# A change to a kernel

A Trainium2 kernel in raw Bass. Each change is traced through the code before it is run; then its result is given, and at the end why.

## The inputs

The reference program's inputs, by name, type and shape:

~~~text
x: float32 [256, 512]
src: int32 [8192]
dst: int32 [8192]
L0_gnn_W: float32 [512, 512]
L0_gnn_b: float32 [512]
L0_gnn_diffusion_weights: float32 [4]
L0_mix_w_qkv: float32 [1536, 512]
L0_mix_w_out: float32 [512, 512]
L0_mix_gamma: float32 [512]
L0_ffn_w_gating: float32 [512, 16]
L0_ffn_w1: float32 [16, 512, 64]
L0_ffn_w2: float32 [16, 64, 512]
L1_gnn_W1: float32 [512, 512]
L1_gnn_a_src1: float32 [8, 64]
L1_gnn_a_dst1: float32 [8, 64]
L1_gnn_b1: float32 [512]
L1_gnn_g1: float32 [512]
L1_gnn_beta1: float32 [512]
L1_gnn_W2: float32 [512, 512]
L1_gnn_a_src2: float32 [1, 512]
L1_gnn_a_dst2: float32 [1, 512]
L1_gnn_b2: float32 [512]
L1_gnn_g2: float32 [512]
L1_gnn_beta2: float32 [512]
L1_mix_W_qkv: float32 [512, 1536]
L1_mix_W_out: float32 [512, 512]
L1_mix_b_out: float32 [512]
L1_ffn_Wr: float32 [512, 8]
L1_ffn_br: float32 [8]
L1_ffn_W1: float32 [8, 512, 64]
L1_ffn_b1: float32 [8, 64]
L1_ffn_W2: float32 [8, 64, 512]
L1_ffn_b2: float32 [8, 512]
~~~

## The kernel

This version passes the check below. Parts that the changes do not touch are left out, as marked.

~~~python
import concourse.bass as bass
from concourse import mybir
from contextlib import ExitStack
def gps_two_layers(nc, A, out):
    f32, bf16, f32r = mybir.dt.float32, mybir.dt.bfloat16, mybir.dt.float32r
    i32, u32 = mybir.dt.int32, mybir.dt.uint32
    ALU, ACT, AX = mybir.AluOpType, mybir.ActivationFunctionType, mybir.AxisListType
    P = 128
    N, D = A["x"].shape
    T = N // P
    C = D // P
    EDGES = A["src"].shape[0]
    ET = EDGES // P
    H, HD = 8, 64
    STEPS = A["diffusion"].shape[0] - 1
    EXPERTS = (16, 8)
# ... lines 17 to 19 left out
    EPS, GATE_EPS = 1e-5, 1e-9
    SLOPE = 0.2
    BIG = 3.0e38
# ... lines 23 to 26 left out
    with ctx:
        def sb(name, shape, dt=f32):
            return ctx.enter_context(nc.sbuf_tensor(name, shape, dt))
        def sem(name):
            return ctx.enter_context(nc.semaphore(name))
# ... lines 32 to 66 left out
        row = {n: rows[:, i, :] for i, n in enumerate(row_names)}
        diffusion = sb("diffusion", [P, STEPS + 1])
# ... lines 69 to 74 left out
        ident = sb("ident", [P, P])
        ones = sb("ones", [P, P])
        before = sb("before", [P, P])
        pick = sb("pick", [2 * H, 2 * H, P], f32r)
        spread = sb("spread", [EXPERTS[0], 8, 2, FF], f32r)
        headmask = sb("headmask", [P, C, H])
        iota_bf = sb("iota_bf", [P, N], bf16)
        iota_f = sb("iota_f", [P, EXPERTS[0]])
        minus_half = sb("minus_half", [P, T])
# ... lines 84 to 86 left out
        xa = sb("xa", [P, T, D])
        xb = sb("xb", [P, T, D])
        xn = sb("xn", [P, T, D])
        xT = sb("xT", [P, C, N])
        q = sb("q", [P, T, D])
        v = sb("v", [P, T, D])
        with nc.sbuf_tensor("xT_lo", [P, C, N], f32r) as xT_lo:
            pass
        ek = sb("ek", [P, T, D])
# ... lines 96 to 100 left out
        ctxbd = sb("ctxbd", [P, C, P])
        hr = sb("hr", [P, T, D])
        sums_i = hr[:, 0, :].bitcast(i32).rearrange("p (g n) -> p g n", g=2)
        sums = hr[:, 1, :].rearrange("p (g n) -> p g n", g=2)
        steps = sb("steps", [P, N + 1])
# ... lines 106 to 126 stand in the diff
        al = sb("al", [P, T, 2 * H])
        rows_hi = sb("rows_hi", [EXPERTS[0], 2, N], f32r)
        rows_lo = sb("rows_lo", [EXPERTS[0], 2, N], f32r)
        alT_hi, alT_lo = rows_hi[:, 1, :], rows_lo[:, 1, :]
# ... lines 131 to 135 left out
        junk = [g[:, :, :].rearrange("p t (a n) -> p (t a) n", a=2) for g in (g_a, g_b)]
        attblk = sb("attblk", [P, C, 2 * H])
        stats = sb("stats", [P, T, 6])
        mv = sb("mv", [P, T, 2])
        veps = sb("veps", [P, T])
        rstd = sb("rstd", [P, T])
        kmax = sb("kmax", [P, C])
        ksum = sb("ksum", [P, C])
# ... lines 144 to 151 stand in the diff
        prob = sb("prob", [P, T, E0])
        prob2 = sb("prob2", [P, T, E0])
        peak, total = sb("peak", [P, T]), sb("total", [P, T])
        weight, flag = sb("weight", [P, T, 2]), sb("flag", [P, T, 2])
# ... lines 156 to 162 left out
        bank = [ctx.enter_context(nc.psum_tensor(f"bank{i}", [P, 512], f32)) for i in range(8)]
        x_in, edges_in, small_in, b_down_in = [sem("x_in0"), sem("x_in1")], sem("edges_in"), sem("small_in"), sem("b_down_in")
        raw_in = [sem(f"raw_in{i}") for i in range(RAWS)]
        b_down_ready = sem("b_down_ready")
        consts, iota_ready, iota_bf_ready = sem("consts"), sem("iota_ready"), sem("iota_bf_ready")
        var_ready, rstd_ready, xn_ready = sem("var_ready"), sem("rstd_ready"), sem("xn_ready")
        xT_full, xT_ready = sem("xT_full"), [sem("xT_ready0"), sem("xT_ready1")]
        k_full, kmax_ready, ekT_ready, ek_full, ek_ready = (sem(n) for n in
            ["k_full", "kmax_ready", "ekT_ready", "ek_full", "ek_ready"])
        q_full, q_shifted, q_exp, q_ready, qT_full, qT_ready = (sem(n) for n in
            ["q_full", "q_shifted", "q_exp", "q_ready", "qT_full", "qT_ready"])
        v_full, v_ready, ctx_full, ctx_ready = (sem(n) for n in
            ["v_full", "v_ready", "ctx_full", "ctx_ready"])
        yT_full, yT_ready, o_full, mix_ready = (sem(n) for n in
            ["yT_full", "yT_ready", "o_full", "mix_ready"])
# ... lines 178 to 185 stand in the diff
            ["gate_ready", "gateT_full", "gateT_rounded", "gateT_ready", "spread_full"])
        up_full, up_ready, gated, down_full = (sem(n) for n in
            ["up_full", "up_ready", "gated", "down_full"])
        wa_full, wa_ready, al_full, al_ready, alT_full, alT_rounded, alT_ready = (sem(n) for n in
            ["wa_full", "wa_ready", "al_full", "al_ready", "alT_full", "alT_rounded", "alT_ready"])
        src_full, max_ready, mT_full, mT_rounded, mT_ready, hx_full, hx_ready = (sem(n) for n in
            ["src_full", "max_ready", "mT_full", "mT_rounded", "mT_ready", "hx_full", "hx_ready"])
        dst_full, z_ready, max_full, shifted, exp_ready, weight_ready = (sem(n) for n in
            ["dst_full", "z_ready", "max_full", "shifted", "exp_ready", "weight_ready"])
        agg_full, y_ready, elu_exp, out_ready, stored = (sem(n) for n in
            ["agg_full", "y_ready", "elu_exp", "out_ready", "stored"])
        degree_ready = sem("degree_ready")
        kinv_ready, sign_loaded = sem("kinv_ready"), sem("sign_loaded")
        xn_less_one, sum_full = sem("xn_less_one"), sem("sum_full")
        w_high, w_low = sem("w_high"), sem("w_low")
        xT_high, xT_low = sem("xT_high"), sem("xT_low")
        dve_step, pool_step = sem("dve_step"), sem("pool_step")
        xT_read = {1: (h_full, 2), 2: (up_full, 4), 3: (v_full, 4), 4: (hx_full, 4)}
        last_read = {"k0": (k_full, 2), "q0": (q_full, 2), "v0": (v_full, 2), "gnn0": (h_full, 2),
                     "out0": (o_full, 2), "w1t": (wa_full, 1), "w2t": (wa_full, 3),
                     "up0": (up_full, 4), "down0": (down_full, 2), "gat1": (hx_full, 2),
                     "k1": (k_full, 4), "q1": (q_full, 4), "v1": (v_full, 4), "out1": (o_full, 4),
# ... lines 208 to 214 left out
        def _(sp):
            for t in range(T):
                sp.dma_start(xa[:, t, :], A["x"][t * P:(t + 1) * P, :]).then_inc(x_in[t], 16)
# ... lines 218 to 223 left out
            sp.dma_start(b_down1, A["b_down1"]).then_inc(b_down_in, 16)
            sp.dma_start(w_gate[:, :, :], A["gate"]).then_inc(small_in, 16)
            sp.dma_start(diffusion[:, :], A["diffusion"].partition_broadcast(P)).then_inc(small_in, 16)
            for n in row_names:
                sp.dma_start(row[n], A[n].partition_broadcast(P)).then_inc(small_in, 16)
# ... lines 229 to 237 left out
            for t in range(T):
                sp.wait_ge(out_ready, t + 1)
                sp.dma_start(out[t * P:(t + 1) * P, :], xa[:, t, :]).then_inc(stored, 16)
# ... lines 241 to 243 left out
        def _(pool):
# ... lines 245 to 253 left out
            then(nc.gpsimd.memset(minus_half[:, :], -0.5))
            then(nc.gpsimd.memset(ident[:, :], 0.0))
            fill(ident[:, :], 0, [[-1, P]], 1)
            nc.gpsimd.memset(ctxbd[:, :, :], 0.0).then_inc(consts, 1)
            def roots(i):
                for t in range(T):
                    pool.wait_ge(var_ready, T * i + t + 1)
                    nc.gpsimd.tensor_tensor(rstd[:, t:t + 1], veps[:, t:t + 1], minus_half[:, t:t + 1], ALU.pow)\
                        .then_inc(rstd_ready, 1)
            roots(0)
# ... lines 264 to 271 left out
            fill(headmask[0:64, :, :], 0, [[2, C], [-1, H]], 0)
            fill(headmask[64:128, :, :], 1, [[2, C], [-1, H]], 0)
            pool.wait_ge(small_in, SMALLS)
            for a in range(2):
# ... lines 276 to 282 stand in the diff
            nc.gpsimd.tensor_scalar(xn[:, :, :], xn[:, :, :], -1.0, None, ALU.add).then_inc(xn_less_one, 1)
            roots(4)
            roots(5)
            roots(6)
        @block.scalar
        def _(act):
            def copy(dst, src):
                return nc.scalar.activation(dst, src, ACT.Copy)
            def xT_part(i, b):
                act.wait_ge(xT_full, T * i + 1)
                if i:
                    act.wait_ge(*xT_read[i])
                copy(xT[:, :, 0:P], bank[b][:, :].rearrange("p (c n) -> p c n", c=C)).then_inc(xT_ready[0], 1)
# ... lines 296 to 306 left out
            def mix_v(L, banks, tiles=range(T)):
                for t in tiles:
# ... lines 309 to 311 left out
                    copy(v[:, t, :], bank[banks[t]][:, :]).then_inc(v_ready, 1)
            def yT_part(L, banks, parts=range(2)):
                for j in parts:
                    act.wait_ge(yT_full, 2 * L + j + 1)
                    if L:
                        act.wait_ge(o_full, 2)
                    copy(yT[:, 2 * j:2 * j + 2, :], bank[banks[j]][:, :].rearrange("p (c n) -> p c n", c=2))\
                        .then_inc(yT_ready, 1)
            def gate_exp(L):
                act.wait_ge(shift_ready, L + 1)
                nc.scalar.activation(prob[:, :, 0:EXPERTS[L]], lg[:, :, 0:EXPERTS[L]], ACT.Exp)\
                    .then_inc(gexp_ready, 1)
            def elu(g, tiles=range(T)):
# ... lines 325 to 335 stand in the diff
            def steps_part(j0, j1):
                for j in range(j0 + 1, j1, 2):
                    if j >= RING:
                        act.wait_ge(onehot_used, j - RING + 1)
                    nc.scalar.activation(onehot[:, j % RING, P:P + N], iota_bf[:, :], ACT.Sign,
                                         bias=turn[:, j:j + 1]).then_inc(steps_ready, 1)
            for a, n in enumerate(("src", "dst")):
# ... lines 343 to 354 left out
            for t in range(T):
                act.wait_ge(ek_full, t + 1)
                copy(ek[:, t, :], bank[4 + t][:, :]).then_inc(ek_ready, 1)
            for j in range(2):
# ... lines 359 to 378 stand in the diff
            gate_exp(0)
            for m in range(8):
                if m == 6:
                    gateT_part(0, 6)
                act.wait_ge(up_full, m // 2 + 1)
                nc.scalar.activation(hid[:, m, :], half(m // 2, m % 2), ACT.Relu).then_inc(up_ready, 1)
            def hx_part(t):
                act.wait_ge(hx_full, t + 1)
                copy(hx[:, t, :, 0:HD], bank[2 + t][:, :].rearrange("p (h n) -> p h n", h=H)).then_inc(hx_ready, 1)
            def alT_part(g, b):
                k = (2 * H, 2)[g]
                act.wait_ge(alT_full, g + 1)
                copy(alT_hi[0:k, :], bank[b][0:k, 0:N]).then_inc(alT_rounded, 1)
# ... lines 392 to 396 left out
            def edge_logits(j):
                act.wait_ge(dst_full, j + 1)
                for s in range(T):
                    for h in range(2):
# ... lines 401 to 413 stand in the diff
                copy(xT_hi[:, :, t * P:(t + 1) * P], xT[:, :, t * P:(t + 1) * P]).then_inc(xT_high, 1)
            alT_part(0, 6)
            hx_part(0)
            act.wait_ge(al_full, 1)
            copy(al[:, :, :], bank[4][:, N:N + T * 2 * H].rearrange("p (t n) -> p t n", t=T)).then_inc(al_ready, 1)
# ... lines 419 to 422 left out
            copy(mT_hi[:, :], bank[2][0:2 * H, 0:N]).then_inc(mT_rounded, 1)
# ... lines 424 to 438 left out
            for t in range(T):
                act.wait_ge(ek_full, 2 + t + 1)
                copy(ek[:, t, :], bank[2 + t][:, :]).then_inc(ek_ready, 1)
            elu(0, (1,))
            act.wait_ge(wa_full, 3)
            copy(wa[:, 2, 2 * H:A2], bank[7][:, 2 * A2 + 2 * H:3 * A2]).then_inc(wa_ready, 1)
            xT_part(3, 0)
            act.wait_ge(kinv_ready, 1)
            for m in range(C):
                act.wait_ge(qT_full, 2 + m // 2 + 1)
                nc.scalar.activation(qT[:, m, :], half(4 + m // 2, m % 2), ACT.Copy,
                                     scale=kinv[:, m:m + 1]).then_inc(qT_ready, 1)
# ... lines 451 to 457 left out
            copy(al[:, :, 0:2], bank[7][:, N:N + T * 2].rearrange("p (t a) -> p t a", t=T))\
# ... lines 459 to 465 left out
            copy(mT_hi[0:1, :], bank[6][0:1, 0:N]).then_inc(mT_rounded, 1)
# ... lines 467 to 482 left out
        def _(dve):
            n = [0]
            V = nc.vector
            def go(ins):
                n[0] += 1
                ins.then_inc(dve_step, 1)
# ... lines 489 to 502 stand in the diff
                        settle(T - 1)
                    go(V.bn_stats(stats[:, t, :], src(t)))
                for t in range(T):
                    settle(T - 1)
                    go(V.bn_aggr(mv[:, t, :], stats[:, t, :]))
                for t in range(T):
                    settle(T - 1 - t)
                    if i:
                        dve.wait_ge(rstd_ready, T * (i - 1) + t + 1)
                    V.tensor_scalar(veps[:, t:t + 1], mv[:, t, 1:2], EPS, None, ALU.add).then_inc(var_ready, 1)
            def norm_rows(i, dst, src, t):
                dve.wait_ge(rstd_ready, T * i + t + 1)
                V.tensor_scalar(dst, src, mv[:, t, 0:1], rstd[:, t:t + 1], ALU.subtract, ALU.mult)\
                    .then_inc(xn_ready, 1)
            def xT_part(i, b):
                dve.wait_ge(xT_full, T * i + 2)
# ... lines 519 to 522 left out
            def k_max(L, parts=range(2)):
                for j in parts:
                    dve.wait_ge(k_full, 2 * L + j + 1)
                    V.tensor_reduce(kmax[:, 2 * j:2 * j + 2], bank[4 + j][:, :].rearrange("p (c n) -> p c n", c=2),
                                    AX.X, ALU.max, negate=True).then_inc(kmax_ready, 1)
            def bc(a, shape):
                return a.unsqueeze(len(a.shape)).broadcast_to(shape)
            def q_shift(L, banks):
                def src(t):
                    return bank[banks[t]][:, :].rearrange("p (h n) -> p h n", h=H)
                for t in range(T):
                    dve.wait_ge(q_full, 2 * L + t + 1)
                    go(V.tensor_reduce(qmax[:, t, :], src(t), AX.X, ALU.max))
                for t in range(T):
                    settle(T - 1 - t)
                    V.tensor_tensor(q[:, t, :].rearrange("p (h n) -> p h n", h=H), src(t),
                                    bc(qmax[:, t, :], [P, H, HD]), ALU.subtract).then_inc(q_shifted, 1)
# ... lines 540 to 552 left out
            def context(b):
                dve.wait_ge(ekT_ready, 4)
                go(V.reciprocal(kinv[:, :], ksum[:, :]))
                settle()
                dve.wait_ge(ctx_full, 1)
                dve.wait_ge(consts, 1)
                for r in range(2):
                    p0, p1 = r * HD, (r + 1) * HD
                    src = bank[b][p0:p1, :].rearrange("p (m n) -> p m n", m=C)[:, :, p0:p1]
                    V.tensor_tensor(ctxbd[p0:p1, :, p0:p1], src, bc(kinv[p0:p1, :], [HD, C, HD]), ALU.mult)\
                        .then_inc(ctx_ready, 1)
            def weight_low(w, c, slot, count):
                dve.wait_ge(w_high, count)
                V.tensor_tensor(w.low(c), w.at(c), high[slot].bitcast(f32), ALU.subtract).then_inc(w_low, 1)
            def gates(L, b, pb):
# ... lines 568 to 579 left out
                V.tensor_tensor(lgE, x, bc(peak[:, :], [P, T, E]), ALU.subtract).then_inc(shift_ready, 1)
# ... lines 581 to 703 left out
            go(V.tensor_copy(b_down_hi[:, :], b_down1))
            settle()
            V.tensor_tensor(b_down_lo[:, :], b_down1, b_down_hi[:, :].bitcast(f32), ALU.subtract)\
# ... lines 707 to 709 left out
            def counts():
# ... lines 711 to 716 left out
                go(V.tensor_tensor(sums[:, 1, :], steps[:, 1:N + 1], steps[:, 0:N], ALU.subtract))
# ... lines 718 to 724 left out
                go(V.scalar_tensor_tensor(far[:, :, :], count[:, :, :], FIELD, sums, ALU.mult, ALU.add))
                V.tensor_tensor(countT[:, 1, :], count[:, 0, :], count[:, 1, :], ALU.add).then_inc(countT_ready, 1)
                settle()
                V.tensor_tensor(countT[:, 0, :], far[:, 0, :], far[:, 1, :], ALU.add).then_inc(countT_ready, 1)
            counts()
            dve.wait_ge(small_in, SMALLS)
            dve.wait_ge(countT_ready, 2)
# ... lines 732 to 742 stand in the diff
                                      far[:, :, :], ALU.min, ALU.max))
            settle()
# ... lines 745 to 814 stand in the diff
                    sl = m[:, t, t * P:(t + 1) * P]
                    go(V.tensor_tensor(sl, sl, ident[:, :], ALU.add))
            settle()
            go(V.tensor_scalar(far[:, :, :], count[:, :, :], 0.0, -FAR, ALU.is_equal, ALU.mult))
            for c in range(C):
                weight_low(Weight("gat1"), c, c, 0 + c + 1)
            for c in range(C):
                weight_low(Weight("q1"), c, 4 + c, 4 + c + 1)
# ... lines 823 to 828 stand in the diff
                norm_rows(3, xn[:, t, :], xa[:, t, :], t)
            xT_part(2, 5)
            def alT_part(g, b):
                k = (2 * H, 2)[g]
                dve.wait_ge(alT_rounded, g + 1)
                V.tensor_tensor(alT_lo[0:k, :], bank[b][0:k, 0:N], alT_hi[0:k, :].bitcast(f32), ALU.subtract)\
                    .then_inc(alT_ready, 1)
            for t in range(T):
# ... lines 837 to 839 left out
                V.tensor_tensor(xT_lo[:, :, cols], xT[:, :, cols], xT_hi[:, :, cols].bitcast(f32), ALU.subtract)\
# ... lines 841 to 843 left out
            for j in range(4):
# ... lines 845 to 848 left out
                for h in range(2):
                    for t in range(T):
                        if h or t:
                            go(ins)
                        ins = V.tensor_tensor_reduce(out=junk[j % 2][:, 2 * h + t, :], in0=half(PAIR[j], h),
                                                     in1=far[:, t, :], scale=1.0, scalar=-BIG, op0=ALU.add, op1=ALU.max,
# ... lines 855 to 863 left out
            V.scalar_tensor_tensor(less[:, :, H:2 * H], al[:, :, H:2 * H], SLOPE, mx[:, :, :],
                                   ALU.mult, ALU.subtract).then_inc(max_ready, 1)
# ... lines 866 to 897 left out
            V.reciprocal(kinv[:, :], ksum[:, :]).then_inc(kinv_ready, 1)
# ... lines 899 to 905 left out
            def normal(g, t):
                dve.wait_ge(rstd_ready, T * (4 + g) + t + 1)
# ... lines 908 to 916 left out
            AGG = ((0, 6), (1, 7))
            def divided(u, t):
                heads, cols = slice(4 * u, 4 * u + 4), slice(4 * u * HD, 4 * (u + 1) * HD)
                src = bank[AGG[t][u]][:, 0:4 * (HD + 1)].rearrange("p (h n) -> p h n", h=4)
# ... lines 921 to 941 left out
            negative(0, x1g, 0).then_inc(xn_ready, 1)
            positive(0, x1g, 1)
            negative(0, x1g, 1).then_inc(xn_ready, 1)
# ... lines 945 to 947 left out
            for t in range(T):
                go(V.tensor_tensor_reduce(out=junk[0][:, t, :], in0=half(2, 0), in1=far[:, t, :],
                                          scale=1.0, scalar=-BIG, op0=ALU.add, op1=ALU.max, accum_out=mx[:, t, 0:1]))
# ... lines 951 to 964 left out
            for s in range(T):
                V.tensor_tensor(logit[:, s, 0, :], logit[:, s, 0, :], half(7, 0), ALU.subtract).then_inc(shifted, 1)
# ... lines 967 to 970 left out
            def rows_ready(t):
                dve.wait_ge(hx_full, 2 + t + 1)
                V.tensor_tensor(h2[:, t, :], bank[5 - t][:, :], row["b2"], ALU.add).then_inc(hx_ready, 1)
# ... lines 974 to 985 left out
            def spread_of(t):
# ... lines 987 to 991 left out
                dve.wait_ge(rstd_ready, T * 4 + t + 1)
                V.tensor_scalar(veps[:, t:t + 1], mv[:, t, 1:2], mx[:, t, 2:3], EPS, ALU.mult, ALU.add)\
                    .then_inc(var_ready, 1)
                go(V.scalar_tensor_tensor(g_a[:, t, :], bank[(3, 7)[t]][:, :], mv[:, t, 0:1], row["g2"],
                                          ALU.subtract, ALU.mult))
            def scaled(t):
                dve.wait_ge(rstd_ready, T * 5 + t + 1)
# ... lines 999 to 1002 left out
            def summed(t):
                settle()
                dve.wait_ge(o_full, 2 + t + 1)
# ... lines 1006 to 1024 left out
            for t in range(T):
                dve.wait_ge(down_full, 2 + t + 1)
                V.tensor_tensor(xa[:, t, :], bank[3 + t][:, :], xb[:, t, :], ALU.add).then_inc(out_ready, 1)
        @block.tensor
        def _(pe):
            mm = nc.tensor.matmul
            def product(dst, lhs, rhs, k):
                for c in range(k):
                    ins = mm(dst, lhs(c), rhs(c), start=c == 0, stop=c == k - 1)
                return ins
# ... lines 1035 to 1039 left out
            def xT_made(i, src, banks, tiles=range(T)):
                for t in tiles:
                    pe.wait_ge(xn_ready, T * i + t + 1)
                    for c in range(C):
                        ins = nc.tensor.transpose(bank[banks[t]][:, c * P:(c + 1) * P], src[:, t, c * P:(c + 1) * P],
                                                  ident[:, :])
                    ins.then_inc(xT_full, 1)
            def rows_of(name, banks, full, i, tiles=range(T)):
                w = Weight(name)
                for t in tiles:
                    pe.wait_ge(xT_ready[t], i + 1)
                    for c in range(C):
                        if t == 0:
                            pe.wait_ge(*arrived(w.unit(c)))
                        ins = mm(bank[banks[t]][:, :], xT_at(c, t), w.at(c), start=c == 0, stop=c == C - 1)
                    ins.then_inc(full, 1)
            def k_of(name, full, i, parts=range(C)):
# ... lines 1057 to 1059 left out
                for m in parts:
                    for c in range(C):
                        pe.wait_ge(*arrived(w.unit(c)))
                        ins = mm(half(4 + m // 2, m % 2), w.at(c, m * P, (m + 1) * P), xT_at(c),
                                 start=c == 0, stop=c == C - 1)
                    if m % 2:
                        ins.then_inc(full, 1)
            def ek_made(L, banks):
                for t in range(T):
                    for m in range(C):
                        ins = nc.tensor.transpose(bank[banks[t]][:, m * P:(m + 1) * P], ekT[:, m, t * P:(t + 1) * P],
                                                  ident[:, :])
                    ins.then_inc(ek_full, 1)
            def qT_made(banks):
                for j in range(2):
                    for m in (2 * j, 2 * j + 1):
                        for t in range(T):
                            o = (m % 2) * N + t * P
                            ins = nc.tensor.transpose(bank[banks[j]][:, o:o + P], q[:, t, m * P:(m + 1) * P],
                                                      ident[:, :])
                    ins.then_inc(qT_full, 1)
            def context(b):
                for m in range(C):
                    cols = slice(m * P, (m + 1) * P)
                    ins = product(bank[b][:, cols], lambda t: ek[:, t, cols], lambda t: v[:, t, cols], T)
                ins.then_inc(ctx_full, 1)
            def yT_made(L, banks):
                for m in range(C):
# ... lines 1088 to 1097 stand in the diff
            def selected(dst, selector, rows_hi, rows_lo):
                mm(dst, selector, rows_hi, start=True, stop=False)
                return mm(dst, selector, rows_lo, start=False, stop=True)
            def positions(L, b):
                E2 = 2 * EXPERTS[L]
                E = EXPERTS[L]
                pe.wait_ge(masks_ready, L + 1)
                mm(bank[b][:, 0:E2], before[:, :], mask[:, 0, 0:E2], start=True, stop=True)
                mm(bank[b][:, E2:2 * E2], ones[:, :], mask[:, 0, 0:E2], start=True, stop=False)
                mm(bank[b][:, E2:2 * E2], before[:, :], mask[:, 1, 0:E2], start=False, stop=True)
                mm(bank[b][:, 2 * E2:2 * E2 + E], ones[:, :], mask[:, 0, 0:E], start=True, stop=False)
                mm(bank[b][:, 2 * E2:2 * E2 + E], ones[:, :], mask[:, 1, 0:E], start=False, stop=True)\
                    .then_inc(pos_full, 1)
            def gate_rows(L, b):
                E = EXPERTS[L]
                pe.wait_ge(gate_ready, L + 1)
                for t in range(T):
                    ins = nc.tensor.transpose(bank[b][0:E, t * P:(t + 1) * P], gate[:, t, 0:E], ident[:, :])
                ins.then_inc(gateT_full, 1)
            def gate_spread(L, banks):
                E = EXPERTS[L]
                pe.wait_ge(gateT_ready, L + 1)
                for m in range(len(banks) * 2):
                    ins = selected(half(banks[m // 2], m % 2), spread[0:E, m, :, :].rearrange("p a f -> p (a f)"),
# ... lines 1122 to 1124 left out
            def up(name, m0, m1, part=range(C)):
                w = Weight(name)
                weights_in(w)
                for m in range(m0, m1):
                    for c in part:
                        ins = mm(half(m // 2, m % 2), w.at(c, m * P, (m + 1) * P), xT_at(c),
# ... lines 1131 to 1158 left out
            def logits(b, L, i, tiles=range(T)):
                E = EXPERTS[L]
                for t in tiles:
                    pe.wait_ge(xT_ready[t], i + 1)
                    ins = product(bank[b][:, N + t * E:N + (t + 1) * E], lambda c: xT_at(c, t),
                                  lambda c: (w_router if L else w_gate)[:, c, 0:E], C)
                if t == T - 1:
                    ins.then_inc(logits_full, 1)
            def attention_weights(g, b, kc):
                w = Weight(("w1t", "w2t")[g])
                weights_in(w)
                o = kc * A2 + (2 * H if g else 0)
                return product(bank[b][:, o:o + (2 if g else 2 * H)], lambda m: w.at(m, kc * P, (kc + 1) * P),
                               (lambda m: att2[:, :, m]) if g else (lambda m: attblk[:, m, :]), C)
            def idle_turns(b, count):
                for _ in range(count):
                    mm(half(b, 0), iota_bf[:, 0:P], iota_bf[:, :], start=True, stop=True)
            pe.wait_ge(iota_bf_ready, 1)
            idle_turns(1, 30)
            pe.wait_ge(consts, 1)
            xT_made(0, xn, (0, 1))
            idle_turns(2, 6)
            k_of("k0", k_full, 0)
            def counts(j0, j1):
                for j in range(j0, j1):
# ... lines 1184 to 1186 left out
                    ins = mm(half(2 + j % 2, 0), onehot[:, j % RING, 0:P], onehot[:, j % RING, P:P + N],
# ... lines 1188 to 1191 left out
            assert ET // 2 * P <= int(FIELD)
            counts(0, 20)
            rows_of("q0", (0, 1), q_full, 0)
            counts(20, 40)
            rows_of("v0", (6, 7), v_full, 0)
# ... lines 1197 to 1199 left out
            pe.wait_ge(q_shifted, 2)
            rows_of("gnn0", (0, 1), h_full, 0, (0,))
            pe.wait_ge(q_ready, 2)
            pe.wait_ge(ek_ready, 2)
# ... lines 1204 to 1261 stand in the diff
            gate_rows(0, 6)
            up("up0", 6, 7)
            gate_spread(0, (4, 5, 7, 6))
            up("up0", 7, 8)
# ... lines 1266 to 1274 stand in the diff
            idle_turns(6, 6)
            def node_rows(g, b, i):
                k, o = ((2 * H, 0), (2, 2 * H))[g]
                narrow_rows(bank[b][0:k, 0:N], lambda c: wa[:, c, o:o + k], i).then_inc(alT_full, 1)
            def node_terms(g, b):
                k = (2 * H, 2)[g]
                for t in range(T):
                    dst, cols = bank[b][:, N + t * k:N + (t + 1) * k], slice(t * P, (t + 1) * P)
                    mm(dst, alT_hi[0:k, cols], pick[0:k, 0:k, 0], start=True, stop=False)
                    ins = mm(dst, alT_lo[0:k, cols], pick[0:k, 0:k, 0], start=False, stop=True)
# ... lines 1285 to 1288 left out
            def broadcast(b, row, rows_hi, rows_lo, full):
                for h in range(2):
                    ins = selected(half(b, h), pick[:, row + h, :], rows_hi, rows_lo)
                ins.then_inc(full, 1)
            pe.wait_ge(alT_ready, 1)
            pe.wait_ge(wa_ready, 2)
# ... lines 1295 to 1303 left out
            for t in range(T):
                ins = nc.tensor.transpose(bank[2][0:2 * H, t * P:(t + 1) * P], less[:, t, :], ident[:, :])
# ... lines 1306 to 1324 left out
            AGG = ((0, 6), (1, 7))
# ... lines 1326 to 1345 left out
            attention_weights(1, 7, 2).then_inc(wa_full, 1)
            xT_made(3, x1g, (0, 1))
            pe.wait_ge(wa_ready, 3)
# ... lines 1349 to 1382 left out
            for t in range(T):
                attn_out("out1", t).then_inc(o_full, 1)
# ... lines 1385 to 1459 left out
~~~

## The check

Each version is built for the chip and then run in the instruction-level simulator with its race detector on. The run must end, and the outputs must be finite and agree with the reference within bounds. A version can fail by a data race, a semaphore race, a deadlock, NaN or inf, wrong values, a read of memory that it has not written, or a refusal by the build. The simulator fills memory that was never written with NaN and refuses most reads of bytes that still belong to an earlier tile.

## Change 1, to the kernel above

~~~diff
--- before.py
+++ after.py
@@ -106,21 +106,25 @@
         both_hi = sb("both_hi", [P, 2, T * D], f32r)
         both_lo = sb("both_lo", [P, 2, T * D], f32r)
         high = [b[:, i, t * D:(t + 1) * D] for b in (both_hi, both_lo) for i in range(2) for t in range(T)]
-        cur_hi = both_hi[:, :, :].rearrange("p i (t n) -> p i t n", t=T)
-        cur_lo = both_lo[:, :, :].rearrange("p i (t n) -> p i t n", t=T)
-        diffused = sb("diffused", [P, T, D])
-        b_down1 = diffused[0:EXPERTS[1], 0, :]
+        def square(b, i):
+            return b[:, i, 0:T * N].rearrange("p (t n) -> p t n", t=T)
+        walk_hi, walk_lo = square(both_hi, 0), square(both_lo, 0)
+        inner_hi, inner_lo = square(both_hi, 1), square(both_lo, 1)
+        reach = xn[:, 0, :].rearrange("p (t n) -> p t n", t=T)
+        x_rows = sb("x_rows", [P, T, D])
+        b_down1 = x_rows[0:EXPERTS[1], 0, :]
         mixed = v
         count = sb("count", [P, T, N])
         countT = sb("countT", [P, T, N])
         linked = sb("linked", [P, T, N], f32r)
         far = sb("far", [P, T, N])
+        inner = far
         iota_i = far[:, 0, :].bitcast(i32)
         edges_i = far[:, 1, 0:2 * ET].bitcast(i32).rearrange("p (a j) -> p a j", a=2)
         hx = sb("hx", [P, T, H, HD + 1])
         h2 = ek
         g_a = hr
-        g_b = diffused
+        g_b = x_rows
         x1g = xn
         A2 = 2 * H + 2
         wa = sb("wa", [P, C, A2])
@@ -144,8 +148,9 @@
         kinv = sb("kinv", [P, C])
         qmax = sb("qmax", [P, T, H])
         qsum = sb("qsum", [P, T, H])
-        degree = sb("degree", [P, T])
-        degree_w = sb("degree_w", [P, STEPS, T])
+        degrees = sb("degrees", [P, 8, T])
+        degree, row_sum, degree_sq, row_sum_w, eps_degree, eps_row_sum = (degrees[:, i, :] for i in range(6))
+        degree_w = degrees[:, 6:8, :]
         E0 = EXPERTS[0]
         lg = sb("lg", [P, T, E0])
         al_slope = lg[:, :, 0:H]
@@ -178,8 +183,12 @@
         onehot_used, turn_ready, steps_ready = sem("onehot_used"), sem("turn_ready"), sem("steps_ready")
         onehot_ready, sums_full, countT_ready, count_full, linked_ready, count_ready = (sem(n) for n in
             ["onehot_ready", "sums_full", "countT_ready", "count_full", "linked_ready", "count_ready"])
-        h_full, hr_ready, cur_rounded, cur_ready, step_full, step_read = (sem(n) for n in
-            ["h_full", "hr_ready", "cur_rounded", "cur_ready", "step_full", "step_read"])
+        h_full, hr_ready, walk_rounded, walk_ready, twice_full = (sem(n) for n in
+            ["h_full", "hr_ready", "walk_rounded", "walk_ready", "twice_full"])
+        inner_made, inner_rounded, inner_ready, inner_full, reach_ready = (sem(n) for n in
+            ["inner_made", "inner_rounded", "inner_ready", "inner_full", "reach_ready"])
+        reached_full, sum_made, centred_ready, mix_scaled, xb_scaled = (sem(n) for n in
+            ["reached_full", "sum_made", "centred_ready", "mix_scaled", "xb_scaled"])
         logits_full, shift_ready, gexp_ready, masks_ready, pos_full = (sem(n) for n in
             ["logits_full", "shift_ready", "gexp_ready", "masks_ready", "pos_full"])
         gate_ready, gateT_full, gateT_rounded, gateT_ready, spread_full = (sem(n) for n in
@@ -276,7 +285,12 @@
                 then(nc.gpsimd.tensor_tensor(attblk[:, :, a * H:(a + 1) * H], headmask[:, :, :],
                                              att1[:, a, :].unsqueeze(2).broadcast_to([P, C, H]), ALU.mult))
             nc.gpsimd.memset(hx[:, :, :, HD:HD + 1], 1.0).then_inc(consts, 1)
-            roots(1)
+            for t in range(T):
+                pool.wait_ge(var_ready, T + t + 1)
+                nc.gpsimd.tensor_tensor(rstd[:, t:t + 1], veps[:, t:t + 1], minus_half[:, t:t + 1], ALU.pow)\
+                    .then_inc(rstd_ready, 1)
+                pool.wait_ge(mix_scaled, t + 1)
+                nc.gpsimd.tensor_tensor(mixed[:, t, :], mixed[:, t, :], x_rows[:, t, :], ALU.add).then_inc(mix_ready, 1)
             roots(2)
             roots(3)
             pool.wait_ge(xT_full, 6)
@@ -325,11 +339,16 @@
                 for t in tiles:
                     act.wait_ge(y_ready, T * g + t + 1)
                     nc.scalar.activation(g_b[:, t, :], g_a[:, t, :], ACT.Exp).then_inc(elu_exp, 1)
-            def diffuse(i, banks):
-                for t in range(T):
-                    act.wait_ge(step_full, T * i + t + 1)
-                    nc.scalar.activation(cur_hi[:, (i + 1) % 2, t, :], bank[banks[t]][:, :], ACT.Copy,
-                                         scale=degree[:, t:t + 1]).then_inc(cur_rounded, 1)
+            def walk_high():
+                act.wait_ge(degree_ready, 1)
+                act.wait_ge(linked_ready, 2)
+                for t in range(T):
+                    nc.scalar.activation(walk_hi[:, t, :], linked[:, t, :].bitcast(f32), ACT.Copy,
+                                         scale=degree[:, t:t + 1]).then_inc(walk_rounded, 1)
+            def inner_high():
+                for t in range(T):
+                    act.wait_ge(inner_made, t + 1)
+                    copy(inner_hi[:, t, :], inner[:, t, :]).then_inc(inner_rounded, 1)
             def gateT_part(L, b):
                 act.wait_ge(gateT_full, L + 1)
                 copy(gateT_hi[0:EXPERTS[L], :], bank[b][0:EXPERTS[L], 0:N]).then_inc(gateT_rounded, 1)
@@ -359,20 +378,18 @@
                 act.wait_ge(qT_full, j + 1)
                 copy(qT[:, 2 * j:2 * j + 2, :], bank[4 + j][:, :].rearrange("p (c n) -> p c n", c=2))\
                     .then_inc(qT_ready, 1)
-            for t in range(T):
-                act.wait_ge(hr_ready, t + 1)
-                copy(cur_hi[:, 0, t, :], hr[:, t, :]).then_inc(cur_rounded, 1)
             yT_part(0, (4, 5))
-            act.wait_ge(linked_ready, 2)
+            walk_high()
             copy(count[:, :, :], bank[3][:, :].rearrange("p (c n) -> p c n", c=T)).then_inc(count_ready, 1)
-            act.wait_ge(degree_ready, 1)
-            diffuse(0, (2, 7))
-            diffuse(1, (3, 4))
+            inner_high()
+            for t in range(T):
+                act.wait_ge(centred_ready, t + 1)
+                act.wait_ge(rstd_ready, T + t + 1)
+                nc.scalar.activation(mixed[:, t, :], mixed[:, t, :], ACT.Copy, scale=rstd[:, t:t + 1])                    .then_inc(mix_scaled, 1)
             xT_part(1, 4)
             act.wait_ge(wa_full, 1)
             copy(wa[:, :, 0:2 * H], bank[6][:, 0:C * A2].rearrange("p (c n) -> p c n", c=C)[:, :, 0:2 * H])
-            copy(wa[:, 0:2, 2 * H:A2], bank[6][:, 0:C * A2].rearrange("p (c n) -> p c n", c=C)[:, 0:2, 2 * H:A2])\
-                .then_inc(wa_ready, 1)
+            copy(wa[:, 0, 2 * H:A2], bank[6][:, 2 * H:A2]).then_inc(wa_ready, 1)
             def weight_high(w, c, slot):
                 act.wait_ge(*arrived(w.unit(c)))
                 copy(high[slot], w.at(c)).then_inc(w_high, 1)
@@ -401,13 +418,14 @@
                         hh = 2 * j + h
                         nc.scalar.activation(logit[:, s, hh, :], half((0, 6)[j % 2], h), ACT.Identity,
                                              bias=al[:, s, hh:hh + 1]).then_inc(z_ready, 1)
-            act.wait_ge(step_full, 6)
+            act.wait_ge(inner_full, T)
             for c in range(C):
                 weight_high(Weight("gat1"), c, c)
             for c in range(C):
                 weight_high(Weight("q1"), c, 4 + c)
             act.wait_ge(wa_full, 2)
-            copy(wa[:, 3, 2 * H:A2], bank[7][:, 3 * A2 + 2 * H:4 * A2]).then_inc(wa_ready, 1)
+            copy(wa[:, 1:C:2, 2 * H:A2], bank[7][:, 0:C * A2].rearrange("p (c n) -> p c n", c=C)[:, 1:C:2, 2 * H:A2])\
+                .then_inc(wa_ready, 1)
             xT_part(2, 4)
             for t in range(T):
                 act.wait_ge(xT_ready[t], 3)
@@ -489,14 +507,18 @@
                 return ins
             def settle(but=0):
                 dve.wait_ge(dve_step, n[0] - but)
-            def variance(i, t, src):
+            def variance(i, t, src, eps=EPS, by=None):
                 go(V.bn_stats(stats[:, t, :], src))
                 settle()
                 go(V.bn_aggr(mv[:, t, :], stats[:, t, :]))
                 settle()
                 if i:
                     dve.wait_ge(rstd_ready, T * (i - 1) + t + 1)
-                V.tensor_scalar(veps[:, t:t + 1], mv[:, t, 1:2], EPS, None, ALU.add).then_inc(var_ready, 1)
+                if by is None:
+                    ins = V.tensor_scalar(veps[:, t:t + 1], mv[:, t, 1:2], eps, None, ALU.add)
+                else:
+                    ins = V.tensor_scalar(veps[:, t:t + 1], mv[:, t, 1:2], by, eps, ALU.mult, ALU.add)
+                ins.then_inc(var_ready, 1)
             def variances(i, src):
                 for t in range(T):
                     if i:
@@ -732,11 +754,8 @@
             def hidden_rows(t):
                 dve.wait_ge(h_full, t + 1)
                 V.tensor_tensor(hr[:, t, :], bank[t][:, :], row["b_gnn0"], ALU.add).then_inc(hr_ready, 1)
+            go(V.tensor_scalar(far[:, :, :], countT[:, :, :], 1.0, None, ALU.min))
             hidden_rows(0)
-            context(6)
-            hidden_rows(1)
-            dve.wait_ge(countT_ready, 2)
-            go(V.tensor_scalar(far[:, :, :], countT[:, :, :], 1.0, None, ALU.min))
             settle()
             dve.wait_ge(count_full, 1)
             go(V.scalar_tensor_tensor(linked[:, :, :], bank[3][:, :].rearrange("p (c n) -> p c n", c=T), 1.0,
@@ -745,70 +764,78 @@
             for t in range(T):
                 sl = linked[:, t, t * P:(t + 1) * P]
                 V.tensor_tensor(sl, sl.bitcast(f32), ident[:, :], ALU.add).then_inc(linked_ready, 1)
+            context(6)
             dve.wait_ge(linked_ready, 2)
-            go(V.tensor_reduce(degree[:, :], linked[:, :, :].bitcast(f32), AX.X, ALU.add))
-            settle()
-            go(V.tensor_scalar(degree[:, :], degree[:, :], 1.0, None, ALU.max))
-            settle()
-            V.reciprocal(degree[:, :], degree[:, :]).then_inc(degree_ready, 1)
+            go(V.tensor_reduce(row_sum[:, :], linked[:, :, :].bitcast(f32), AX.X, ALU.add))
+            settle()
+            go(V.tensor_scalar(row_sum[:, :], row_sum[:, :], 1.0, None, ALU.max))
+            settle()
+            V.reciprocal(degree[:, :], row_sum[:, :]).then_inc(degree_ready, 1)
+            hidden_rows(1)
+            dve.wait_ge(degree_ready, 1)
+            assert STEPS == 3
+            go(V.tensor_scalar(row_sum_w[:, :], row_sum[:, :], diffusion[:, 0:1], None, ALU.mult))
+            for i in range(2):
+                go(V.tensor_scalar(degree_w[:, i, :], degree[:, :], diffusion[:, i + 2:i + 3], None, ALU.mult))
+            go(V.tensor_tensor(degree_sq[:, :], degree[:, :], degree[:, :], ALU.mult))
+            go(V.tensor_tensor(eps_row_sum[:, :], row_sum[:, :], row_sum[:, :], ALU.mult))
+            for t in range(T):
+                go(V.tensor_scalar(reach[:, t, :], linked[:, t, :].bitcast(f32), diffusion[:, 1:2], None, ALU.mult))
+            settle()
+            go(V.tensor_scalar(eps_degree[:, :], degree_sq[:, :], EPS, None, ALU.mult))
+            go(V.tensor_scalar(eps_row_sum[:, :], eps_row_sum[:, :], EPS, None, ALU.mult))
+            for t in range(T):
+                go(V.tensor_scalar(inner[:, t, :], linked[:, t, :].bitcast(f32), degree_w[:, 0, t:t + 1], None, ALU.mult))
+            for t in range(T):
+                sl = reach[:, t, t * P:(t + 1) * P]
+                go(V.scalar_tensor_tensor(sl, ident[:, :], row_sum_w[:, t:t + 1], sl, ALU.mult, ALU.add))
+            for t in range(T):
+                dve.wait_ge(walk_rounded, t + 1)
+                V.scalar_tensor_tensor(walk_lo[:, t, :], linked[:, t, :].bitcast(f32), degree[:, t:t + 1],
+                                       walk_hi[:, t, :].bitcast(f32), ALU.mult, ALU.subtract).then_inc(walk_ready, 1)
             dve.wait_ge(b_down_ready, 1)
             for t in range(T):
-                dve.wait_ge(cur_rounded, t + 1)
-                V.tensor_tensor(cur_lo[:, 0, t, :], hr[:, t, :], cur_hi[:, 0, t, :].bitcast(f32), ALU.subtract)\
-                    .then_inc(cur_ready, 1)
-            for t in range(T):
-                go(V.tensor_scalar(diffused[:, t, :], hr[:, t, :], diffusion[:, 0:1], None, ALU.mult))
-            dve.wait_ge(degree_ready, 1)
-            for i in range(STEPS):
-                go(V.tensor_scalar(degree_w[:, i, :], degree[:, :], diffusion[:, i + 1:i + 2], None, ALU.mult))
-            STEPB = ((2, 7), (3, 4), (2, 7))
-            def diffuse(i):
-                settle()
-                for t in range(T):
-                    src = bank[STEPB[i][t]][:, :]
-                    if i < STEPS - 1:
-                        dve.wait_ge(cur_rounded, T * (i + 1) + t + 1)
-                        V.scalar_tensor_tensor(cur_lo[:, (i + 1) % 2, t, :], src, degree[:, t:t + 1],
-                                               cur_hi[:, (i + 1) % 2, t, :].bitcast(f32), ALU.mult, ALU.subtract)\
-                            .then_inc(cur_ready, 1)
-                for t in range(T):
-                    add_step(i, t)
-            def add_step(i, t):
-                dve.wait_ge(step_full, T * i + t + 1)
-                V.scalar_tensor_tensor(diffused[:, t, :], bank[STEPB[i][t]][:, :], degree_w[:, i, t:t + 1],
-                                       diffused[:, t, :], ALU.mult, ALU.add).then_inc(step_read, 1)
+                go(V.tensor_scalar(x_rows[:, t, :], xa[:, t, :], row_sum[:, t:t + 1], None, ALU.mult))
+            settle()
+            for t in range(T):
+                dve.wait_ge(twice_full, T)
+                V.scalar_tensor_tensor(inner[:, t, :], bank[2][:, t * N:(t + 1) * N], degree_w[:, 1, t:t + 1],
+                                       inner[:, t, :], ALU.mult, ALU.add).then_inc(inner_made, 1)
+            for t in range(T):
+                dve.wait_ge(inner_rounded, t + 1)
+                dve.wait_ge(inner_made, t + 1)
+                V.tensor_tensor(inner_lo[:, t, :], inner[:, t, :], inner_hi[:, t, :].bitcast(f32), ALU.subtract)\
+                    .then_inc(inner_ready, 1)
             def mixture(t):
                 dve.wait_ge(o_full, t + 1)
-                variance(1, t, bank[t][:, :])
-                go(V.scalar_tensor_tensor(mixed[:, t, :], bank[t][:, :], mv[:, t, 0:1], row["gamma0"],
-                                          ALU.subtract, ALU.mult))
-                settle()
-                dve.wait_ge(rstd_ready, T + t + 1)
-                V.scalar_tensor_tensor(mixed[:, t, :], mixed[:, t, :], rstd[:, t:t + 1], xa[:, t, :],
-                                       ALU.mult, ALU.add).then_inc(mix_ready, 1)
+                variance(1, t, bank[t][:, :], eps_degree[:, t:t + 1], degree_sq[:, t:t + 1])
+                V.scalar_tensor_tensor(mixed[:, t, :], bank[t][:, :], mv[:, t, 0:1], row["gamma0"],
+                                       ALU.subtract, ALU.mult).then_inc(centred_ready, 1)
             mixture(0)
-            diffuse(0)
+            for t in range(T):
+                dve.wait_ge(inner_full, T)
+                V.tensor_tensor(reach[:, t, :], bank[7][:, t * N:(t + 1) * N], reach[:, t, :], ALU.add)\
+                    .then_inc(reach_ready, 1)
             mixture(1)
-            dve.wait_ge(step_read, 2)
-            diffuse(1)
-            dve.wait_ge(step_read, 4)
-            dve.wait_ge(mix_ready, 2)
-            def residual(t):
-                dve.wait_ge(step_read, 4 + t + 1)
-                go(V.scalar_tensor_tensor(xb[:, t, :], diffused[:, t, :], 0.0, mixed[:, t, :], ALU.max, ALU.add))
-                settle()
-                variance(2, t, xb[:, t, :])
-            add_step(2, 0)
-            residual(0)
-            add_step(2, 1)
-            dve.wait_ge(xT_full, 2)
+            def summed_rows(t):
+                dve.wait_ge(mix_ready, t + 1)
+                dve.wait_ge(reached_full, t + 1)
+                V.scalar_tensor_tensor(xb[:, t, :], bank[2 + t][:, :], 0.0, mixed[:, t, :], ALU.max, ALU.add)\
+                    .then_inc(sum_made, 1)
+                dve.wait_ge(sum_made, t + 1)
+            summed_rows(0)
+            variance(2, 0, xb[:, 0, :], eps_row_sum[:, 0:1])
+            summed_rows(1)
             norm_rows(2, xn[:, 0, :], xb[:, 0, :], 0)
-            residual(1)
+            variance(2, 1, xb[:, 1, :], eps_row_sum[:, 1:2])
             norm_rows(2, xn[:, 1, :], xb[:, 1, :], 1)
             xT_part(1, 5)
-            gates(0, 6, 7)
+            gates(0, 7, 7)
             gateT_part(0, 6)
             gate_hidden(0, (4, 5, 7, 6))
+            for t in range(T):
+                dve.wait_ge(xn_ready, T + t + 1)
+                V.tensor_scalar(xb[:, t, :], xb[:, t, :], degree[:, t:t + 1], None, ALU.mult).then_inc(xb_scaled, 1)
             dve.wait_ge(count_ready, 1)
             for t in range(T):
                 for m in (count, countT):
@@ -823,6 +850,7 @@
             dve.wait_ge(xT_full, 4)
             for t in range(T):
                 dve.wait_ge(down_full, t + 1)
+                dve.wait_ge(xb_scaled, t + 1)
                 go(V.tensor_tensor(xa[:, t, :], bank[t][:, :], xb[:, t, :], ALU.add))
                 settle()
                 variance(3, t, xa[:, t, :])
@@ -1088,10 +1116,10 @@
                     ins = mm(half(banks[m // 2], m % 2), ctxbd[:, m, :], qT[:, m, :], start=True, stop=True)
                     if m % 2:
                         ins.then_inc(yT_full, 1)
-            def attn_out(name, t):
+            def attn_out(name, t, part=range(C)):
                 w = Weight(name)
                 weights_in(w)
-                for m in range(C):
+                for m in part:
                     ins = mm(bank[t][:, :], yT[:, m, t * P:(t + 1) * P], w.at(m), start=m == 0,
                              stop=m == C - 1)
                 return ins
@@ -1204,58 +1232,51 @@
             qT_made((4, 5))
             pe.wait_ge(v_ready, 2)
             context(6)
-            rows_of("gnn0", (0, 1), h_full, 0, (1,))
             pe.wait_ge(countT_ready, 2)
             for t in range(T):
                 for s in range(T):
                     ins = nc.tensor.transpose(bank[3][:, t * N + s * P:t * N + (s + 1) * P],
                                               countT[:, s, t * P:(t + 1) * P], ident[:, :])
             ins.then_inc(count_full, 1)
+            rows_of("gnn0", (0, 1), h_full, 0, (1,))
             pe.wait_ge(ctx_ready, 2)
             pe.wait_ge(qT_ready, 2)
             yT_made(0, (4, 5))
             pe.wait_ge(small_in, SMALLS)
             attention_weights(1, 6, 0)
-            def diffuse(i, banks):
+            def linked_times(b, rhs_hi, rhs_lo, full):
                 for t in range(T):
                     for s in range(T):
                         adj = linked[:, s, t * P:(t + 1) * P]
-                        mm(bank[banks[t]][:, :], adj, cur_hi[:, i % 2, s, :], start=s == 0, stop=False)
-                        ins = mm(bank[banks[t]][:, :], adj, cur_lo[:, i % 2, s, :], start=False, stop=s == T - 1)
-                    ins.then_inc(step_full, 1)
+                        mm(bank[b][:, t * N:(t + 1) * N], adj, rhs_hi[:, s, :], start=s == 0, stop=False)
+                        ins = mm(bank[b][:, t * N:(t + 1) * N], adj, rhs_lo[:, s, :], start=False, stop=s == T - 1)
+                    ins.then_inc(full, 1)
             pe.wait_ge(hr_ready, 2)
             pe.wait_ge(yT_ready, 2)
-            attn_out("out0", 0).then_inc(o_full, 1)
+            attn_out("out0", 0, range(0, 2))
             pe.wait_ge(linked_ready, 2)
-            pe.wait_ge(cur_ready, 2)
-            diffuse(0, (2, 7))
-            attn_out("out0", 1).then_inc(o_full, 1)
+            pe.wait_ge(walk_ready, 2)
+            linked_times(2, walk_hi, walk_lo, twice_full)
+            attn_out("out0", 0, range(2, C)).then_inc(o_full, 1)
+            attn_out("out0", 1, range(0, 2))
+            pe.wait_ge(inner_ready, 2)
+            linked_times(7, inner_hi, inner_lo, inner_full)
+            attn_out("out0", 1, range(2, C)).then_inc(o_full, 1)
+            pe.wait_ge(reach_ready, 2)
+            pe.wait_ge(count_ready, 1)
+            for t in range(T):
+                product(bank[2 + t][:, :], lambda s: reach[:, s, t * P:(t + 1) * P], lambda s: hr[:, s, :], T)\
+                    .then_inc(reached_full, 1)
             pe.wait_ge(consts, 2)
-            pe.wait_ge(count_ready, 1)
-            pe.wait_ge(cur_ready, 4)
-            diffuse(1, (3, 4))
-            attention_weights(1, 6, 1)
-            idle_turns(5, 9)
-            pe.wait_ge(cur_ready, 6)
-            pe.wait_ge(step_read, 2)
-            diffuse(2, (2, 7))
             attention_weights(0, 6, 0)
-            idle_turns(5, 7)
             attention_weights(0, 6, 1)
-            idle_turns(5, 7)
+            xT_made(1, xn, (4, 5), (0,))
             attention_weights(0, 6, 2)
-            idle_turns(5, 3)
-            pe.wait_ge(step_read, 4)
-            xT_made(1, xn, (4, 5), (0,))
+            logits(7, 0, 1, (0,))
+            xT_made(1, xn, (4, 5), (1,))
             attention_weights(0, 6, 3).then_inc(wa_full, 1)
-            idle_turns(5, 12)
-            xT_made(1, xn, (4, 5), (1,))
-            pe.wait_ge(mix_ready, 2)
-            pe.wait_ge(step_read, 6)
-            pe.wait_ge(wa_ready, 1)
-            logits(6, 0, 1, (0,))
-            idle_turns(2, 5)
-            logits(6, 0, 1, (1,))
+            logits(7, 0, 1, (1,))
+            pe.wait_ge(sum_made, 2)
             up("up0", 0, 4)
             positions(0, 7)
             up("up0", 4, 6)
@@ -1266,9 +1287,10 @@
             for part in (range(0, 4), range(4, 8)):
                 for t in range(T):
                     down("down0", t, bank[t][:, :], 8, 0, False, part)
-            idle_turns(5, 6)
+            idle_turns(5, 2)
+            attention_weights(1, 7, 1)
             attention_weights(1, 7, 3).then_inc(wa_full, 1)
-            idle_turns(5, 6)
+            idle_turns(5, 2)
             xT_made(2, xn, (4, 5), (0,))
             idle_turns(5, 4)
             xT_made(2, xn, (4, 5), (1,))
~~~

### Trace

1. Hunks in order.
   - Buffers: `cur_hi/cur_lo` become `walk_hi/lo` (half 0) and `inner_hi/lo` (half 1) of `both_hi/both_lo`. `reach` aliases `xn[:, 0, :]`, `inner` aliases `far`, and `diffused` becomes `x_rows`.
   - `degrees` holds eight [P, T] rows. Four semaphores go and thirteen come.
   - Pool: `roots(1)` is unrolled with an add into `mixed`.
   - ACT: `walk_high`, `inner_high`, scaling of `mixed`, and changed `wa` copies.
   - DVE: `variance` gains `eps` and `by`; the linked, degree, diffusion and residual parts are rewritten; logits read from bank 7; `xb` is scaled back by `degree`.
   - PE: `attn_out` is split, `linked_times` uses banks 2 and 7, the reach product uses banks 2 and 3, logits go to bank 7, and the wait `wa_ready, 1` goes.

2. Algebra. Let L be `linked` and R the clamped row sums. `walk` is R⁻¹L, so bank 2 gets L R⁻¹ L. `degree_w` uses `diffusion[:, i + 2:i + 3]`, so `inner` = d2 R⁻¹L + d3 R⁻¹L R⁻¹L. Bank 7 gets L·inner, and `reach` adds d1 L and d0 R on the diagonal: the whole is R times the old polynomial. The lhsT use needs symmetry. L is a min/max of count and its transpose plus identity, and each term keeps symmetry. ReLU commutes with the positive row scale.

3. Does the norm match? `variance(1, ...)` gives veps = var/R² + EPS/R², so rstd = R/sqrt(var+EPS). `mixed` is then R times the old normalised term, and Pool adds `x_rows` = R·xa. `xb` is R times the old value. `variance(2, ...)` uses EPS·R², so the normalised rows are unchanged, and the later multiply by `degree` restores `xb` before `xa` is formed. Values agree.

4. Aliases. N=256, T=2, D=512 fit the views: `square` takes 512 of 1024 elements and `reach` exactly 512. Could `reach` overwrite `xn` while PE still transposes it? DVE reaches those writes after `hidden_rows(0)` waited on `h_full`, incremented by matmuls issued later than `xT_made(0, ...)`; the Trainium skill's tensor engine page says matmuls complete in program order. Later `norm_rows(2, xn[:, 0, :], ...)` follows `summed_rows(1)`, which waits `reached_full, 2`, so the product has finished reading `reach`. The removed `xT_full, 2` wait is covered.

5. `far`/`inner`: the clamp into `far` follows `dve.wait_ge(countT_ready, 2)`, printed above it. `linked` consumes it with a settle; `inner` is written after `linked_ready` 2. `far` is next rewritten with `-FAR`, after ACT's read was confirmed by `inner_rounded`. `x_rows` overwrites `b_down1` only after `b_down_ready`.

6. DVE read-after-write. `row_sum` is settled, and `degree` is waited by `degree_ready`. The block of `go` writes (`row_sum_w`, `degree_w`, `degree_sq`, `eps_row_sum`, `reach`) has a `settle()` before their consumers. The diagonal of `reach`, `inner` and `x_rows` are settled before the `inner` add. `inner_lo` waits `inner_made` and `inner_rounded`. `bn_stats` on `xb` follows the wait on `sum_made`. Each is closed.

7. Semaphore progress. PE: half of out0 tile 0, wait `walk_ready` 2, bank 2, `twice_full` 2, rest and `o_full` 1, half of tile 1, wait `inner_ready` 2, bank 7, `o_full` 2, wait `reach_ready` 2. DVE needs `walk_rounded` (ACT, after degree and yT), `twice_full`, `inner_rounded` (ACT after `inner_made`), `o_full` 1, `inner_full` 2, `o_full` 2. No edge points backward. `context(6)` now follows `linked`, which needs `count_full`; PE emits that before its wait on `ctx_ready`, so no cycle.

8. Pool loop: t=0 waits var_ready 3, gives rstd_ready 3, then mix_scaled 1 and mix_ready 1; t=1 uses 4, 4, 2, 2. ACT scales after `centred_ready` and rstd_ready 3 then 4. Could `roots(2)` overwrite rstd while ACT reads it? var_ready 5 comes after `summed_rows(0)` waited mix_ready 1, hence after ACT's read; tile 1 likewise. Pool reads `x_rows` after a chain from the settled DVE write through `centred_ready` and `mix_scaled`. All its operands are SBUF, as Pool requires.

9. PSUM. Open group tile 0 in bank 0 spans work in bank 2; tile 1 in bank 1 spans bank 7. Those are different banks, so the PSUM page's `first_mm` clearing does not touch them. In banks 2 and 7 the t=0 group ends before t=1 begins. Bank 2 is rewritten after `reach_ready` 2, later in DVE order than `inner`'s read; bank 3 after `count_ready`. `up("up0", 0, 4)` and later banks wait `sum_made` 2, covering banks 0 to 3.

10. The dropped `wa_ready, 1` wait: bank 6 holds attention weights that ACT copies, and `gate_rows(0, 6)` overwrites it. Does anything order them? `gate_rows` waits `gate_ready`, which rests on `gate_exp(0)` through `gexp_ready`. ACT issues `gate_exp(0)` after both `wa` copies, and the skill calls that queue strict FIFO. The logits moved to bank 7, so nothing writes bank 6 sooner.

11. Bank 7 for logits and positions: `logits(7, ...)` follows the PE wait on `reach_ready`. `positions(0, 7)` waits `masks_ready`, made from those logits; columns 0:80 against 256:288. Most of the body of `gates` is left out, so a later bank read there cannot be ruled out from print.

12. `wa`: bank 6 supplies kc 0 of the second layer at columns 16:18; later starts clear bits, not data. kc 1 and 3 now come from bank 7 before `wa_full` 2, and ACT copies `1:C:2`; kc 2 keeps its own later copy. Counts stay 1, 2, 3.

13. Weight staging: ACT's `weight_high` waits `inner_full, T`, after which all walk and inner matmuls have finished and DVE has read both hi halves. `hr` is later reused as `g_a` after `reached_full`.

14. Forecast: no fault is met in the printed lines. The riskiest new access is the write of bank 6 without the `wa_ready` wait, closed by `act.wait_ge(shift_ready, L + 1)` and the `gexp_ready` chain behind `pe.wait_ge(gate_ready, L + 1)`. The residual doubt is bank 7 shared by logits and positions inside the unseen part of `gates`. A pass is expected.

Verdict before the run: it passes the check (chance of passing: 82 in 100).

### Result

The version passed the check. It also gave the right result on a Trainium2 chip.

## Why change 1 passed

A near version failed with a data race:

~~~text
PsumBankConflict: PSUM bank conflict (core 0): Activation READ(bank6) and the earlier PE WRITE(bank6) both use PSUM bank 6, partitions 0-31, and nothing orders them: the earlier instruction is PE instruction #249 and engine Activation is only synchronized with PE instructions through #240.
Prior Instruction I-1732 :  PE Matmult out=[dt.float32@bank6_set+272:[[512, 128], [1, 16]]] in=[dt.float32@w_gate_set+48:[[64, 128], [1, 16]], dt.float32@xT_set+896:[[1024, 128], [1, 128]]] start_tensor_calc=False stop_tensor_calc=True tile_size=(128, 128) tile_position=(0, 0)  update:S[logits_full]++1
[cut]
~~~

From that version to this one:

~~~diff
--- before.py
+++ after.py
@@ -831,9 +831,9 @@
             norm_rows(2, xn[:, 1, :], xb[:, 1, :], 1)
             xT_part(1, 5)
-            gates(0, 6, 7)
+            gates(0, 7, 7)
             gateT_part(0, 6)
             gate_hidden(0, (4, 5, 7, 6))
             for t in range(T):
-                dve.wait_ge(xn_ready, 2 * T + t + 1)
+                dve.wait_ge(xn_ready, T + t + 1)
                 V.tensor_scalar(xb[:, t, :], xb[:, t, :], degree[:, t:t + 1], None, ALU.mult).then_inc(xb_scaled, 1)
             dve.wait_ge(count_ready, 1)
@@ -1273,10 +1273,9 @@
             xT_made(1, xn, (4, 5), (0,))
             attention_weights(0, 6, 2)
-            logits(6, 0, 1, (0,))
+            logits(7, 0, 1, (0,))
             xT_made(1, xn, (4, 5), (1,))
             attention_weights(0, 6, 3).then_inc(wa_full, 1)
+            logits(7, 0, 1, (1,))
             pe.wait_ge(sum_made, 2)
-            idle_turns(2, 5)
-            logits(6, 0, 1, (1,))
             up("up0", 0, 4)
             positions(0, 7)
~~~

PE no longer waits on `wa_ready` before the router logits, while ACT copies bank 6 after `wa_full` 1. The passing version keeps PE off bank 6 in that window. `logits(7, 0, 1, (1,))`, issued right after `attention_weights(0, 6, 3).then_inc(wa_full, 1)`, writes bank 7, which PE may use since `pe.wait_ge(reach_ready, 2)`. The next PE write of bank 6 is `gate_rows(0, 6)`, behind `gate_ready`. That semaphore depends on `gate_exp(0)`, which ACT issues after both `wa` copies.

The near version issued `logits(6, 0, 1, (1,))` after the same increment. Its message names a Matmult into bank 6 at +272, which is N + E = 256 + 16, tile 1 of the logits, updating `logits_full`, against an Activation read of bank 6. That read is likely the first `wa` copy: Activation was ordered only through PE #240, the writer is #249. The old kernel was protected by `pe.wait_ge(wa_ready, 1)`. The rule is the PSUM page's: two engines must not use one bank and quadrant at once, disjoint columns included. The message agrees.

The near version's `2 * T + t + 1` asks `xn_ready` for 5 and 6. Those counts appear to come from `norm_rows(3, ...)`, later on DVE, so a hang is likely behind the race; not run.

The trace in hindsight. The forecast was right. Step 10 decided it: the dropped `wa_ready` wait leaves bank 6 exposed, and the logits' move to bank 7 leaves `gate_rows(0, 6)` as the next writer. The recounts hold: thirteen new semaphores, logits at 256:288 against positions at 0:80, `var_ready` 5 for `roots(2)`. Steps 10 and 11 rested partly on the left-out body of `gates`; the run settles the bank 7 doubt of step 11 for the simulator, and the chip gave the right result. The trace never tested `dve.wait_ge(xn_ready, T + t + 1)` before the `xb` scaling; its values 3 and 4 come from `norm_rows(2, ...)`, already issued.

To carry over. When a change drops a wait that guarded a PSUM bank's evacuation, find the next write of that bank on TensorE, at any column, and the semaphore chain that places it after the reader.
